# Causal attention: PSUM banks, the probability ring and the Q/K turning schedule rearranged

A Trainium2 kernel in raw Bass, reviewed for correctness before it was run.

## The reference

~~~python
import numpy as np
import jax
import jax.numpy as jnp
def _softmax(x, axis=-1):
    return jax.nn.softmax(x, axis=axis)
def _gelu(x):
    return jax.nn.gelu(x, approximate=True)
def _silu(x):
    return jax.nn.silu(x)
def _sigmoid(x):
    return jax.nn.sigmoid(x)
def _layernorm(x, axis=-1, eps=1e-05):
    m = jnp.mean(x, axis=axis, keepdims=True)
    v = jnp.var(x, axis=axis, keepdims=True)
    return (x - m) / jnp.sqrt(v + eps)
def _scatter_add(tgt, idx, src, axis=0):
    return tgt.at[idx].add(src)
def _segment_sum(src, seg, n):
    return jax.ops.segment_sum(src, seg, n)
kernel_name = 'mk_conv_attn_hybrid_d2_conv_nchw384_r4_2e5aeb'
def setup_inputs(seed: int=0):
    np.random.seed(seed)
    _w = jnp.asarray
    def _rec_inputs():
        import jax
        import jax.numpy as jnp
        _gk = jax.random.key(seed)
        x = -0.0004039 + 1 * jax.random.normal(jax.random.fold_in(_gk, 1), (32, 96, 32, 32), jnp.float32)
        return x
    x = _rec_inputs()
    def _L0_conv_setup():
        import math
        import jax, jax.numpy as jnp
        import numpy as np
        C = 96
        NH = 8
        HD = C // NH
        HIDDEN = int(C * 4.0)
        EPS = 1e-05
        key = jax.random.key(seed)
        ks = jax.random.split(key, 8)
        s = 0.02
        return {'x': jax.random.normal(ks[0], (32, C, 32, 32), dtype=jnp.float32), 'qkv_w': jax.random.normal(ks[1], (C, 3 * C), dtype=jnp.float32) * s, 'proj_w': jax.random.normal(ks[2], (C, C), dtype=jnp.float32) * s, 'proj_b': jnp.zeros((C,), dtype=jnp.float32), 'ln_g': jnp.ones((C,), dtype=jnp.float32), 'ln_b': jnp.zeros((C,), dtype=jnp.float32), 'fc1_w': jax.random.normal(ks[3], (C, HIDDEN), dtype=jnp.float32) * s, 'fc1_b': jnp.zeros((HIDDEN,), dtype=jnp.float32), 'fc2_w': jax.random.normal(ks[4], (HIDDEN, C), dtype=jnp.float32) * s, 'fc2_b': jnp.zeros((C,), dtype=jnp.float32)}
    _L0_conv_all = _L0_conv_setup()
    _L0_conv_in = {k: v for k, v in _L0_conv_all.items() if k in ('qkv_w', 'proj_w', 'proj_b', 'ln_g', 'ln_b', 'fc1_w', 'fc1_b', 'fc2_w', 'fc2_b')}
    del _L0_conv_all
    def _L1_attn_setup():
        import jax, jax.numpy as jnp
        import numpy as np
        N_HEADS = 6
        key = jax.random.key(seed)
        ks = jax.random.split(key, 5)
        B, T, C = (32, 64, 96)
        s = 0.02
        return {'x': jax.random.normal(ks[0], (B, T, C), jnp.float32), 'Wk': jax.random.normal(ks[1], (C, C), jnp.float32) * s, 'Wq': jax.random.normal(ks[2], (C, C), jnp.float32) * s, 'Wv': jax.random.normal(ks[3], (C, C), jnp.float32) * s, 'Wp': jax.random.normal(ks[4], (C, C), jnp.float32) * s, 'bp': jnp.zeros((C,), jnp.float32)}
    _L1_attn_all = _L1_attn_setup()
    _L1_attn_in = {k: v for k, v in _L1_attn_all.items() if k in ('Wk', 'Wq', 'Wv', 'Wp', 'bp')}
    del _L1_attn_all
    def _L1_ffn_setup():
        import jax, jax.numpy as jnp
        import numpy as np
        NUM_GROUPS = 5
        EPS = 1e-05
        QB = 128.0
        def _binarize_weights_groupwise(W):
            n_out = W.shape[0]
            gs = n_out // NUM_GROUPS
            Wb = jnp.zeros_like(W)
            for g in range(NUM_GROUPS):
                wg = W[g * gs:(g + 1) * gs]
                z = wg - wg.mean()
                ste = z + jax.lax.stop_gradient(jnp.sign(z) - z)
                Wb = Wb.at[g * gs:(g + 1) * gs].set(ste)
            return Wb
        def _quantize_activations_groupwise(x):
            n = x.shape[0]
            gs = n // NUM_GROUPS
            xq = jnp.zeros_like(x)
            for g in range(NUM_GROUPS):
                ag = x[g * gs:(g + 1) * gs]
                gamma = jnp.max(jnp.abs(ag))
                xq = xq.at[g * gs:(g + 1) * gs].set(jnp.clip(ag * QB / (gamma + EPS), -QB + EPS, QB - EPS))
            return xq
        def _bitlinear(x, W, b):
            Wb = _binarize_weights_groupwise(W)
            y = jnp.einsum('btc,oc->bto', x, Wb) + b
            return _quantize_activations_groupwise(y)
        key = jax.random.key(seed)
        k1, k2, k3, k4, k5 = jax.random.split(key, 5)
        B, T, C = (10, 512, 96)
        H = 4 * C
        lim1 = 1.0 / np.sqrt(C)
        lim2 = 1.0 / np.sqrt(H)
        x = jax.random.normal(k1, (B, T, C), dtype=jnp.float32)
        W1 = jax.random.uniform(k2, (H, C), minval=-lim1, maxval=lim1, dtype=jnp.float32)
        b1 = jax.random.uniform(k3, (H,), minval=-lim1, maxval=lim1, dtype=jnp.float32)
        W2 = jax.random.uniform(k4, (C, H), minval=-lim2, maxval=lim2, dtype=jnp.float32)
        b2 = jax.random.uniform(k5, (C,), minval=-lim2, maxval=lim2, dtype=jnp.float32)
        return {'x': x, 'W1': W1, 'b1': b1, 'W2': W2, 'b2': b2}
    _L1_ffn_all = _L1_ffn_setup()
    _L1_ffn_in = {k: v for k, v in _L1_ffn_all.items() if k in ('W1', 'b1', 'W2', 'b2')}
    del _L1_ffn_all
    return {'x': x, 'L0_conv_qkv_w': _L0_conv_in['qkv_w'], 'L0_conv_proj_w': _L0_conv_in['proj_w'], 'L0_conv_proj_b': _L0_conv_in['proj_b'], 'L0_conv_ln_g': _L0_conv_in['ln_g'], 'L0_conv_ln_b': _L0_conv_in['ln_b'], 'L0_conv_fc1_w': _L0_conv_in['fc1_w'], 'L0_conv_fc1_b': _L0_conv_in['fc1_b'], 'L0_conv_fc2_w': _L0_conv_in['fc2_w'], 'L0_conv_fc2_b': _L0_conv_in['fc2_b'], 'L1_attn_Wk': _L1_attn_in['Wk'], 'L1_attn_Wq': _L1_attn_in['Wq'], 'L1_attn_Wv': _L1_attn_in['Wv'], 'L1_attn_Wp': _L1_attn_in['Wp'], 'L1_attn_bp': _L1_attn_in['bp'], 'L1_ffn_W1': _L1_ffn_in['W1'], 'L1_ffn_b1': _L1_ffn_in['b1'], 'L1_ffn_W2': _L1_ffn_in['W2'], 'L1_ffn_b2': _L1_ffn_in['b2']}
def reference(x, L0_conv_qkv_w, L0_conv_proj_w, L0_conv_proj_b, L0_conv_ln_g, L0_conv_ln_b, L0_conv_fc1_w, L0_conv_fc1_b, L0_conv_fc2_w, L0_conv_fc2_b, L1_attn_Wk, L1_attn_Wq, L1_attn_Wv, L1_attn_Wp, L1_attn_bp, L1_ffn_W1, L1_ffn_b1, L1_ffn_W2, L1_ffn_b2):
    import jax
    import jax.numpy as jnp
    def _L0_conv_ref(x, qkv_w, proj_w, proj_b, ln_g, ln_b, fc1_w, fc1_b, fc2_w, fc2_b):
        import math
        import jax, jax.numpy as jnp
        import numpy as np
        C = 96
        NH = 8
        HD = C // NH
        HIDDEN = int(C * 4.0)
        EPS = 1e-05
        B, Cc, H, W = x.shape
        L = H * W
        xs = jnp.transpose(x, (0, 2, 3, 1)).reshape(B, L, Cc)
        mu = jnp.mean(xs, axis=-1, keepdims=True)
        var = jnp.mean((xs - mu) ** 2, axis=-1, keepdims=True)
        xn = (xs - mu) / jnp.sqrt(var + EPS) * ln_g + ln_b
        mid = jax.nn.silu(xn @ fc1_w + fc1_b) @ fc2_w + fc2_b
        mid = mid.reshape(B, L, NH, HD).transpose(0, 2, 1, 3)
        qkv = (xs @ qkv_w).reshape(B, L, 3, NH, HD).transpose(2, 0, 3, 1, 4)
        q, k, v = (qkv[0], qkv[1], qkv[2])
        q = q / jnp.linalg.norm(q, axis=-1, keepdims=True)
        k = k / jnp.linalg.norm(k, axis=-1, keepdims=True)
        attn = jnp.einsum('bhld,bhle->bhde', k, v)
        o = 0.5 * v + 1.0 / math.pi * jnp.einsum('bhld,bhde->bhle', q, attn)
        o = o / jnp.linalg.norm(o, axis=-1, keepdims=True)
        o = o + mid
        o = o.transpose(0, 2, 1, 3).reshape(B, L, Cc)
        o = o @ proj_w + proj_b
        return jnp.transpose(o, (0, 2, 1)).reshape(B, Cc, H, W)
    def _L1_attn_ref(x, Wk, Wq, Wv, Wp, bp):
        import jax, jax.numpy as jnp
        import numpy as np
        N_HEADS = 6
        B, T, C = x.shape
        H = N_HEADS
        hs = C // H
        k = (x @ Wk).reshape(B, H, T, hs)
        q = (x @ Wq).reshape(B, H, T, hs)
        v = (x @ Wv).reshape(B, H, T, hs)
        scale = C ** (-0.5)
        wei = jnp.einsum('bhtd,bhsd->bhts', q, k) * scale
        mask = jnp.tril(jnp.ones((T, T), dtype=bool))
        wei = jnp.where(mask, wei, -jnp.inf)
        wei = jax.nn.softmax(wei, axis=-1)
        out = jnp.einsum('bhts,bhsd->bhtd', wei, v).reshape(B, T, C)
        return out @ Wp + bp
    def _L1_ffn_ref(x, W1, b1, W2, b2):
        import jax, jax.numpy as jnp
        import numpy as np
        NUM_GROUPS = 5
        EPS = 1e-05
        QB = 128.0
        def _binarize_weights_groupwise(W):
            n_out = W.shape[0]
            gs = n_out // NUM_GROUPS
            Wb = jnp.zeros_like(W)
            for g in range(NUM_GROUPS):
                wg = W[g * gs:(g + 1) * gs]
                z = wg - wg.mean()
                ste = z + jax.lax.stop_gradient(jnp.sign(z) - z)
                Wb = Wb.at[g * gs:(g + 1) * gs].set(ste)
            return Wb
        def _quantize_activations_groupwise(x):
            n = x.shape[0]
            gs = n // NUM_GROUPS
            xq = jnp.zeros_like(x)
            for g in range(NUM_GROUPS):
                ag = x[g * gs:(g + 1) * gs]
                gamma = jnp.max(jnp.abs(ag))
                xq = xq.at[g * gs:(g + 1) * gs].set(jnp.clip(ag * QB / (gamma + EPS), -QB + EPS, QB - EPS))
            return xq
        def _bitlinear(x, W, b):
            Wb = _binarize_weights_groupwise(W)
            y = jnp.einsum('btc,oc->bto', x, Wb) + b
            return _quantize_activations_groupwise(y)
        h = _bitlinear(x, W1, b1)
        h = jax.nn.gelu(h, approximate=False)
        out = _bitlinear(h, W2, b2)
        return out
    def _gn(v, G=32, eps=1e-05):
        B_, C_, H_, W_ = v.shape
        g = v.reshape(B_, G, C_ // G, H_, W_)
        m = jnp.mean(g, axis=(2, 3, 4), keepdims=True)
        s = jnp.var(g, axis=(2, 3, 4), keepdims=True)
        return ((g - m) / jnp.sqrt(s + eps)).reshape(v.shape)
    def _ln_c(v, eps=1e-06):
        m = jnp.mean(v, axis=1, keepdims=True)
        s = jnp.var(v, axis=1, keepdims=True)
        return (v - m) / jnp.sqrt(s + eps)
    def _ln_t(v, eps=1e-05):
        m = jnp.mean(v, axis=-1, keepdims=True)
        s = jnp.var(v, axis=-1, keepdims=True)
        return (v - m) / jnp.sqrt(s + eps)
    def _to_tokens(v):
        B_, C_, H_, W_ = v.shape
        return v.reshape(B_, C_, H_ * W_).transpose(0, 2, 1)
    def _from_tokens(t, like):
        B_, C_, H_, W_ = like.shape
        return t.transpose(0, 2, 1).reshape(B_, C_, H_, W_)
    x = x + _L0_conv_ref(_gn(x), L0_conv_qkv_w, L0_conv_proj_w, L0_conv_proj_b, L0_conv_ln_g, L0_conv_ln_b, L0_conv_fc1_w, L0_conv_fc1_b, L0_conv_fc2_w, L0_conv_fc2_b)
    t = _to_tokens(x)
    t = t + _L1_attn_ref(_ln_t(t), L1_attn_Wk, L1_attn_Wq, L1_attn_Wv, L1_attn_Wp, L1_attn_bp)
    t = t + _L1_ffn_ref(_ln_t(t), L1_ffn_W1, L1_ffn_b1, L1_ffn_W2, L1_ffn_b2)
    x = _from_tokens(t, x)
    return x
_drawn_inputs = setup_inputs
def setup_inputs(seed=0):
    import zlib
    import numpy as np
    out = dict(_drawn_inputs(seed))
    spreads = {'L0_conv_proj_b': (0.0, 0.1),
     'L0_conv_ln_g': (1.0, 0.6),
     'L0_conv_ln_b': (0.0, 0.8),
     'L0_conv_fc1_b': (0.0, 0.8),
     'L0_conv_fc2_b': (0.0, 0.395),
     'L1_attn_bp': (0.0, 0.1)}
    factors = {'L0_conv_fc1_w': 6.614,
     'L0_conv_fc2_w': 5.674,
     'L1_attn_Wk': 8.0,
     'L1_attn_Wq': 8.0,
     'L1_attn_Wv': 8.0,
     'L1_attn_Wp': 8.0,
     'L1_ffn_b1': 8.0,
     'L1_ffn_b2': 8.0}
    for name, (base, spread) in spreads.items():
        noise = np.random.default_rng([zlib.crc32(name.encode()), seed]).standard_normal(out[name].shape)
        drawn = base * np.exp(spread * noise) if base else spread * noise
        out[name] = jnp.asarray(drawn.astype(out[name].dtype))
    for name, factor in factors.items():
        out[name] = (out[name] * factor).astype(out[name].dtype)
    return out
~~~

## The kernel before

This version passed the check below.

Parts that the change does not touch are left out, as marked.

~~~python
import concourse.bass as bass
from concourse import mybir
from contextlib import ExitStack
import math
FP32 = mybir.dt.float32
BF16 = mybir.dt.bfloat16
U32 = mybir.dt.uint32
ALU = mybir.AluOpType
ACT = mybir.ActivationFunctionType
AX = mybir.AxisListType
BATCH, C, SIDE = 32, 96, 32
L = SIDE * SIDE
P = 128
TILES = L // P
BANK = 512
HIDDEN = 4 * C
CHUNKS = HIDDEN // P
GN_CH = C // 32
LIN_HEADS, LIN_DIM = 8, C // 8
HEADS, HD = 6, C // 6
ROWS = L * C // HD
NHEADS = BATCH * HEADS
PW = 3 * HD // 2
PACK = PW + HD + PW
STACK = 6 * HD
GROUPS = 5
GB = BATCH // GROUPS
QB, QEPS = 128.0, 1e-5
NEG = -1.0e30
def _bcast(ap, axis, n):
# ... lines 31 to 33 left out
    return ap.broadcast_to(shape)
def _above(sem_wait, sem, value):
    if not isinstance(value, int) or value > 0:
        sem_wait(sem, value)
def _constants(nc, ctx):
    def sb(name, shape, dt=FP32):
        return ctx.enter_context(nc.sbuf_tensor(name, shape, dt))
# ... lines 41 to 63 left out
def prepare(nc, w, A):
    ctx = ExitStack()
    with ctx:
        def sb(name, shape, dt=FP32):
            return ctx.enter_context(nc.sbuf_tensor(name, shape, dt))
        def sem(name):
            return ctx.enter_context(nc.semaphore(name))
# ... lines 71 to 96 left out
        bank = [ctx.enter_context(nc.psum_tensor(f"prep{i}", [P, BANK], FP32)) for i in range(8)]
# ... lines 98 to 120 left out
        NLOADS = len(loads)
        MADE = 16
        with nc.Block() as block:
# ... lines 124 to 209 left out
            def _(pe):
# ... lines 211 to 229 left out
                pe.matmul(bank[1][0:C, 0:GROUPS], ones1[:, 0:C], s1[:, :], start=True, stop=True)
                pe.matmul(bank[2][:, 0:GROUPS], ones2[:, :], sp2[:, :], start=True, stop=True).then_inc(products, 1)
def _pipeline(eng, body, items, stages, unroll):
    first = -(-(stages + 2) // unroll) * unroll
# ... lines 234 to 242 left out
    for i in range(last, items + stages - 1):
        peeled(i)
def _dmas(lap, slot, back, slots):
    return (lap + ((slot - back) // slots + 1)) * 16
def conv_block(nc, w, x_in, x1, rows):
    with ExitStack() as ctx:
        def sb(name, shape, dt=FP32):
            return ctx.enter_context(nc.sbuf_tensor("cb_" + name, shape, dt))
        def sem(name):
            return ctx.enter_context(nc.semaphore("cb_" + name))
        X = sb("x", [C, 2, L])
        XR = sb("x_again", [C, 2, L])
        X1 = sb("x1", [C, 2, L])
        XS = sb("xs", [C, 2, L])
        STATS = sb("stats", [C, 2, 6])
        MV = sb("mean_var", [C, 4])
        GS = sb("group_stats", [C, 4])
        GV = sb("group_var", [C, 3])
        QKV = sb("qkv", [P, 2, TILES, 4 * C])
        SQ = sb("squares", [P, TILES, 3 * C])
        NS = sb("norm_sums", [P, TILES, 16])
        NR = sb("norm_roots", [P, 2, TILES, 16])
        VS = sb("var_sums", [P, TILES])
        VR = sb("var_roots", [P, TILES])
        KR = sb("k_scale", [P, TILES, 8])
        XRS = sb("x_scale", [P, TILES])
        KH = sb("k_hat", [P, 2, TILES, C])
        XN = sb("xn", [P, 2, TILES, C])
        QV = sb("q_norm_v", [P, 2, TILES, C])
        O = sb("o", [P, TILES, C])
        OSQ = sb("o_squares", [P, TILES, C])
        OS = sb("o_sums", [P, TILES * 8])
        OR = sb("o_roots", [P, TILES * 8])
        OI = sb("o_scale", [P, TILES * 8])
        OH = sb("o_hat", [P, TILES, C])
        AM = sb("attn_matrix", [C, C])
        MM = sb("query_matrix", [C, C])
        XNT = sb("xn_t", [C, L])
        OHT = sb("o_hat_t", [C, L])
        HT = sb("hidden_t", [P, 2, CHUNKS, L])
        AQKV = sb("a_qkv", [P, 2, TILES, 3 * C])
        ASQ = sb("a_squares", [P, TILES, C])
        AVS = sb("a_var_sums", [P, TILES])
        AVR = sb("a_var_roots", [P, TILES])
        ASC = sb("a_scale", [P, 2, TILES])
        AQK = sb("a_qk", [P, TILES * HEADS, 2, HD])
        AR1 = sb("a_rest", [P, TILES * HEADS, 2, HD])
        PK = sb("packed", [P, 2, TILES * HEADS, PACK], U32)
        def part(slot, n):
            return PK[:, slot, :, :].bitcast(BF16).rearrange("p r (m d) -> p r m d", d=HD)[:, :, n:n + 6:5, :]
        pq, pt, pf, po = (ctx.enter_context(nc.psum_tensor("cb_ps_" + n, [P, 2 * BANK], FP32))
                          for n in ("qkv", "turn", "hidden", "out"))
        KV, M_, G_ = po[0:C, 0:C], po[0:C, C:2 * C], po[0:C, 2 * C:2 * C + 3]
# ... lines 296 to 304 left out
        S = {n: sem(n) for n in names}
        def halves(ps):
            return ps[:, :].rearrange("p (a n) -> p a n", a=2)[:, :, 0:4 * C]
        with nc.Block() as block:
            @block.sync
            def _(sp):
                def body(i, r, lap, on):
                    if on(0):
                        _above(sp.wait_ge, S["xs_ready"], i - 1)
                        sp.dma_start(X[:, r, :], x_in[i]).then_inc(x_loaded[r], 16)
                    if on(3):
                        _above(sp.wait_ge, S["x1_ready"], i - 4)
                        sp.dma_start(XR[:, (r + 1) % 2, :], x_in[i - 3]).then_inc(xr_loaded[(r + 1) % 2], 16)
                    if on(4):
# ... lines 319 to 330 left out
            def _(dve):
                def body(i, r, lap, on):
# ... lines 333 to 336 left out
                    if on(0):
# ... lines 338 to 340 left out
                        dve.wait_ge(S["bn_parts"], 2 * i + 2)
                        _above(dve.wait_ge, S["g_done"], i)
                    if on(2):
                        dve.wait_ge(S["kv_done"], i - 1)
# ... lines 345 to 350 left out
                    if on(3):
# ... lines 352 to 354 left out
                        dve.wait_ge(S["o_roots"], i - 2)
                        _above(dve.wait_ge, S["ohat_ready"], i - 3)
                        dve.reciprocal(OI[:, :], OR[:, :]).then_inc(S["o_scale"], 1)
                    if on(0):
# ... lines 359 to 366 left out
                    if on(5):
                        dve.wait_ge(S["a_roots"], i - 4)
                        _above(dve.wait_ge, S["v_ready"], i - 6)
                        dve.reciprocal(ASC[:, q, :], AVR[:, :]).then_inc(S["a_scale"], 1)
                        dve.wait_ge(S["a_scale"], i - 4)
                        _above(dve.wait_ge, S["rest_ready"], i - 5)
                        dve.tensor_tensor(AQK[:, :, :, :].rearrange("p (t j) s d -> p t (j s d)", j=HEADS),
                                          AQKV[:, q, :, 0:2 * C], _bcast(ASC[:, q, :], 2, 2 * C),
# ... lines 375 to 394 left out
                    if on(3):
                        dve.wait_ge(S["out_done"], i - 2)
                        dve.wait_ge(xr_loaded[q], _dmas(lap, r, 3, 2))
                        _above(dve.wait_ge, x1_stored[q], _dmas(lap, r, 5, 2))
                        _above(dve.wait_ge, S["a_psum"], TILES * (i - 4))
                        dve.scalar_tensor_tensor(out=X1[:, q, :], in0=po[0:C, :], scalar=w["out_bias"][:, 0:1],
                                                 in1=XR[:, q, :], op0=ALU.add, op1=ALU.add).then_inc(S["x1_ready"], 1)
                    if on(2):
                        dve.wait_ge(S["u_done"], i - 1)
                        dve.wait_ge(S["qv_ready"], i - 1)
                        _above(dve.wait_ge, S["ohat_ready"], i - 2)
                        dve.scalar_tensor_tensor(out=O[:, :, :].rearrange("p (a t) c -> p a (t c)", a=2),
                                                 in0=QV[:, r, :, :].rearrange("p (a t) c -> p a (t c)", a=2),
                                                 scalar=0.5, in1=halves(pf), op0=ALU.mult,
                                                 op1=ALU.add).then_inc(S["o_ready"], 1)
                    if on(0):
                        dve.wait_ge(S["gn_std"], i + 1)
                        dve.reciprocal(GV[:, 2:3], GV[:, 1:2]).then_inc(S["gn_scale"], 1)
                        dve.wait_ge(S["gn_scale"], i + 1)
                        _above(dve.wait_ge, S["u_done"], i - 1)
                        dve.tensor_scalar(XS[:, r, :], X[:, r, :], GS[:, 0:1], GV[:, 2:3], ALU.subtract,
                                          ALU.mult).then_inc(S["xs_ready"], 1)
                _pipeline(dve, body, BATCH, 7, 2)
            @block.gpsimd
            def _(pool):
                def body(i, r, lap, on):
                    q = (r + 1) % 2
                    if on(3):
                        pool.wait_ge(S["o_scale"], i - 2)
                        _above(pool.wait_ge, S["oht_psum"], i - 3)
                        pool.tensor_tensor(OH[:, :, :].rearrange("p t (h d) -> p (t h) d", d=LIN_DIM),
                                           O[:, :, :].rearrange("p t (h d) -> p (t h) d", d=LIN_DIM),
                                           _bcast(OI[:, :], 2, LIN_DIM), ALU.mult).then_inc(S["ohat_ready"], 1)
                    if on(5):
                        pool.wait_ge(S["a_scale"], i - 4)
                        _above(pool.wait_ge, rows_stored[q], _dmas(lap, r, 7, 2))
                        v = PK[:, q, :, PW:PW + HD].bitcast(FP32).rearrange("p (t j) d -> p t j d", j=HEADS)
                        pool.tensor_tensor(v, AQKV[:, q, :, 2 * C:3 * C].rearrange("p t (j d) -> p t j d", d=HD),
                                           _bcast(_bcast(ASC[:, q, :], 2, HEADS), 3, HD),
                                           ALU.mult).then_inc(S["v_ready"], 1)
                        pool.wait_ge(S["high_ready"], i - 4)
                        _above(pool.wait_ge, S["low_ready"], i - 5)
                        pool.tensor_tensor(AR1[:, :, :, :], AQK[:, :, :, :], part(q, 0),
                                           ALU.subtract).then_inc(S["rest_ready"], 1)
# ... lines 439 to 445 left out
            def _(act):
                def body(i, r, lap, on):
# ... lines 448 to 451 left out
                    if on(2):
                        act.wait_ge(S["xnt_psum"], i - 1)
                        act.activation(XNT[:, :], pt[0:C, :], ACT.Copy).then_inc(S["xnt_ready"], 1)
                    if on(6):
                        act.wait_ge(S["rest_ready"], i - 5)
                        act.activation(part(r, 1), AR1[:, :, :, :], ACT.Copy).then_inc(S["mid_ready"], 1)
                    if on(5):
                        act.wait_ge(S["a_sums"], i - 4)
# ... lines 460 to 464 left out
                    if on(1):
                        for t in range(TILES):
                            act.wait_ge(S["qkv_psum"], 8 * (i - 1) + t + 1)
                            act.activation(QKV[:, q, t, :], pq[:, (t % 2) * BANK:(t % 2) * BANK + 4 * C],
                                           ACT.Copy).then_inc(S["qkv_copied"], 1)
                        act.wait_ge(S["qkv_copied"], 8 * i)
                        act.activation(SQ[:, :, 2 * C:3 * C], QKV[:, q, :, 3 * C:4 * C],
                                       ACT.Square).then_inc(S["squares"], 1)
                        act.activation(SQ[:, :, 0:2 * C], QKV[:, q, :, 0:2 * C], ACT.Square).then_inc(S["squares"], 1)
                    if on(3):
                        act.wait_ge(S["oht_psum"], i - 2)
                        act.activation(OHT[:, :], pt[0:C, :], ACT.Copy).then_inc(S["oht_ready"], 1)
                    if on(5):
                        act.wait_ge(S["qk_ready"], i - 4)
                        _above(act.wait_ge, rows_stored[q], _dmas(lap, r, 7, 2))
                        act.activation(part(q, 0), AQK[:, :, :, :], ACT.Copy).then_inc(S["high_ready"], 1)
                    if on(0):
                        act.wait_ge(S["gn_var"], i + 1)
# ... lines 483 to 495 left out
                    if on(4):
                        for t in range(TILES):
                            act.wait_ge(S["a_psum"], TILES * (i - 4) + t + 1)
                            if t == 0:
                                _above(act.wait_ge, S["v_ready"], i - 5)
                                _above(act.wait_ge, S["a_sums"], i - 4)
                            act.activation(AQKV[:, r, t, :], pq[:, (t % 2) * BANK:(t % 2) * BANK + 3 * C], ACT.Copy)
                            act.activation(ASQ[:, t, :], pq[:, (t % 2) * BANK + 3 * C:(t % 2) * BANK + 4 * C],
# ... lines 504 to 506 left out
            def _(pe):
# ... lines 508 to 513 left out
                def body(i, r, lap, on):
                    q = (r + 1) % 2
                    if on(2):
                        pe.wait_ge(S["xn_ready"], i - 1)
                        _above(pe.wait_ge, S["oht_ready"], i - 3)
                        for t in range(TILES):
                            mm = pe.transpose(pt[0:C, t * P:(t + 1) * P], XN[:, r, t, :], w["ident"][:, :])
# ... lines 521 to 555 left out
                    if on(2):
                        pe.wait_ge(S["xnt_ready"], i - 1)
                        _above(pe.wait_ge, S["o_ready"], i - 2)
                        hidden(i, 0)
                    if on(3):
                        if on(2):
                            pe.wait_ge(S["m_ready"], i - 1)
                        for a in range(2):
# ... lines 564 to 567 left out
                            if a == 0:
                                pe.wait_ge(S["oht_ready"], i - 2)
                            mm = pe.matmul(po[0:C, half], w["proj"][:, :], OHT[:, half], start=False, stop=True)
                        mm.then_inc(S["out_done"], 1)
                    if on(2):
                        hidden(i, 1)
                        hidden(i, 2)
                    if on(4):
                        for t in range(TILES):
                            if t >= 2:
                                pe.wait_ge(S["a_copied"], 8 * (i - 4) + t - 1)
                            elif on(1):
                                pe.wait_ge(S["qkv_copied"], 8 * (i - 1) + t + 7)
                            elif on(5):
                                pe.wait_ge(S["a_copied"], 8 * (i - 5) + t + 7)
                            pe.matmul(pq[:, (t % 2) * BANK:(t % 2) * BANK + 4 * C], X1[:, r, t * P:(t + 1) * P],
                                      w["w_attn"][:, :], start=True, stop=True).then_inc(S["a_psum"], 1)
                    if on(2):
                        pe.wait_ge(S["m_ready"], i - 1)
                        pe.wait_ge(S["hid_ready"], 6 * (i - 1))
                        for t in range(TILES):
                            c0 = (t // 4) * BANK + (t % 4) * C
                            mm = pe.matmul(pf[:, c0:c0 + C], XS[:, r, t * P:(t + 1) * P], MM[:, :], start=True,
                                           stop=True)
                        mm.then_inc(S["u_done"], 1)
# ... lines 593 to 596 left out
        q0 = kb * P
        units.append([(kb, q0, BANK, 0)])
        rest = L - q0 - BANK
        if rest:
            other = TILES - kb
            units.append([(kb, q0 + BANK, rest, 0), (other, other * P, kb * P, rest)])
    return units
def causal_attention(nc, w, rows, att):
    scale = C ** -0.5
    UNITS = _score_units()
    NU = len(UNITS)
    QUNITS = [(qb, k0, min(BANK, (qb + 1) * P - k0)) for qb in range(TILES)
              for k0 in range(0, (qb + 1) * P, BANK)]
    NQ = len(QUNITS)
    SLOTS = 4
    RING = 3
    QBANKS, KBANKS = 3, 2
    LAG = 2
    VW = 32
    Q_COPIES, K_COPIES = (3, 4), (6, 7)
    QG = P // VW
    with ExitStack() as ctx:
        def sb(name, shape, dt=FP32):
            return ctx.enter_context(nc.sbuf_tensor("at_" + name, shape, dt))
        def pb(name, shape, dt=FP32):
            return ctx.enter_context(nc.psum_tensor("at_ps_" + name, shape, dt))
        def sem(name):
            return ctx.enter_context(nc.semaphore("at_" + name))
        ST = sb("stacks", [P, SLOTS, TILES, PW + PACK + PW], U32)
        V = sb("v", [P, SLOTS, TILES, VW])
        QT = sb("q_t", [P, SLOTS, L], BF16)
        KT = sb("k_t", [P, SLOTS, L], BF16)
        MX = sb("unit_max", [P, TILES, 2])
        NM = sb("neg_max", [P, TILES])
        MP = sb("max_parts", [P, TILES, 32], BF16)
        PR = sb("probs", [P, RING, BANK])
        RC = sb("recip", [P, TILES])
        ONE = sb("one", [P, 1, 1])
        OT = sb("out_t", [P, 2 * P])
        AT = sb("att", [P, SLOTS, TILES, HD])
        pq = pb("queries", [P, QBANKS, BANK])
        pk = pb("keys", [P, KBANKS, BANK])
        pv = pb("values", [P, BANK])
        turned = pb("turn", [P, L], BF16)
        po = pb("out", [P, BANK])
        out_t = pv[:, 0:2 * P]
        out_ps = po[:, 0:2 * P].rearrange("p (t d) -> p t d", d=VW)
        loaded = [sem(f"loaded{i}") for i in range(SLOTS)]
        stored = [sem(f"stored{i}") for i in range(SLOTS)]
        names = ("set_up zeros_set one_set max_set parts_set spread q_turned k_turned q_ready k_ready q_scores unit_max head_max "
                 "max_high max_parts max_turned max_ready k_scores probs values out_copied out_turned recip out_ready").split()
        S = {n: sem(n) for n in names}
        src = rows.rearrange("b l (j n) -> (b l j) n", n=PACK).rearrange("(h t p) n -> h p t n", t=TILES, p=P)
        dst = att.rearrange("b l (j d) -> (b l j) d", d=HD).rearrange("(h t p) d -> h p t d", t=TILES, p=P)
        def k_stack(slot):
            return ST[:, slot, :, 0:2 * PW].bitcast(BF16)
        def q_stack(slot):
            return ST[:, slot, :, 2 * PW + HD:4 * PW + HD].bitcast(BF16)
        with nc.Block() as block:
            @block.sync
            def _(sp):
                def body(i, r, lap, on):
                    if on(0):
                        _above(sp.wait_ge, S["k_turned"], i - SLOTS + 1)
                        _above(sp.wait_ge, S["spread"], i - SLOTS + 1)
                        sp.dma_start(ST[:, r, :, PW:PW + PACK], src[i]).then_inc(loaded[r], 16)
                    if on(5):
                        q = (r - 5) % SLOTS
                        sp.wait_ge(S["out_ready"], i - 4)
                        sp.dma_start(dst[i - 5], AT[:, q, :, :]).then_inc(stored[q], 16)
                _pipeline(sp, body, NHEADS, 6, SLOTS)
                for r in range(SLOTS):
                    sp.wait_ge(stored[r], 16 * (NHEADS // SLOTS))
            @block.gpsimd
            def _(pool):
                pool.memset(V[:, :, :, HD:VW], 0.0).then_inc(S["zeros_set"], 1)
                pool.wait_ge(S["zeros_set"], 1)
                pool.memset(V[:, :, :, HD:HD + 1], 1.0)
                pool.memset(ONE[:, :, :], 1.0).then_inc(S["one_set"], 1)
                pool.wait_ge(S["one_set"], 1)
                def body(i, r, lap, on):
                    if on(0):
                        pool.wait_ge(loaded[r], _dmas(lap, r, 0, SLOTS))
                        _above(pool.wait_ge, S["values"], NU * (i - SLOTS + 1))
                        v = ST[:, r, :, 2 * PW:2 * PW + HD].bitcast(FP32)
                        pool.tensor_tensor(V[:, r, :, 0:HD], v, ONE[:, :, :].broadcast_to([P, TILES, HD]), ALU.mult)
                        ks, qs = k_stack(r), q_stack(r)
                        pool.tensor_copy(ks[:, :, 0:2 * HD], ks[:, :, 3 * HD:5 * HD])
                        pool.tensor_copy(ks[:, :, 2 * HD:3 * HD], ks[:, :, 3 * HD:4 * HD])
                        pool.tensor_copy(qs[:, :, 3 * HD:4 * HD], qs[:, :, HD:2 * HD])
                        high = qs[:, :, 0:HD].rearrange("p t (m d) -> p t m d", m=1)
                        pool.tensor_copy(qs[:, :, 4 * HD:6 * HD].rearrange("p t (m d) -> p t m d", m=2),
                                         high.broadcast_to([P, TILES, 2, HD])).then_inc(S["spread"], 1)
                _pipeline(pool, body, NHEADS, 5, SLOTS)
            @block.tensor
            def _(pe):
                pe.wait_ge(S["set_up"], 2)
                def turn_q(i, r):
                    pe.wait_ge(S["spread"], i + 1)
                    _above(pe.wait_ge, S["max_ready"], i - 1)
                    for t in range(TILES):
                        mm = pe.transpose(turned[0:STACK, t * P:(t + 1) * P], q_stack(r)[:, t, :], w["ident_bf"][:, :])
                    mm.then_inc(S["q_turned"], 1)
                def turn_k(i, r):
                    pe.wait_ge(S["q_ready"], 2 * i + 2)
                    for t in range(TILES):
                        mm = pe.transpose(turned[0:STACK, t * P:(t + 1) * P], k_stack(r)[:, t, :], w["ident_bf"][:, :])
                    mm.then_inc(S["k_turned"], 1)
                def turn_max(h, last):
                    pe.wait_ge(S["max_parts"], h + 1)
                    if not last:
                        pe.wait_ge(S["k_ready"], 2 * h + 4)
                    for t in range(TILES):
                        mm = pe.transpose(turned[96:128, t * P:(t + 1) * P], MP[:, t, :], w["ident_bf"][:, :])
                    mm.then_inc(S["max_turned"], 1)
                def turn_out(h):
                    pe.wait_ge(S["out_copied"], h + 1)
                    _above(pe.wait_ge, S["out_ready"], h)
                    for a in range(2):
                        mm = pe.transpose(po[:, a * P:(a + 1) * P], OT[:, a * P:(a + 1) * P], w["ident"][:, :])
                    mm.then_inc(S["out_turned"], 1)
                def query_scores(h, slot, u):
                    qb, k0, n = QUNITS[u]
                    if u == 0:
                        pe.wait_ge(S["q_ready"], 2 * h + 2)
                        pe.wait_ge(S["k_ready"], 2 * h + 2)
                    _above(pe.wait_ge, S["unit_max"], NQ * h + u - QBANKS + 1)
                    diag = k0 + n == (qb + 1) * P
                    mm = pe.matmul(pq[:, u % QBANKS, 0:n], QT[0:STACK, slot, qb * P:(qb + 1) * P],
                                   KT[0:STACK, slot, k0:k0 + n], start=True, stop=True)
                    if diag:
                        mm = pe.matmul(pq[:, u % QBANKS, n - P:n], w["ident_bf"][:, :], w["mask_queries"][:, :],
                                       start=False, stop=True, skip_group_check=True)
                    mm.then_inc(S["q_scores"], 1)
                def key_scores(h, slot, u):
                    if u == 0:
                        pe.wait_ge(S["max_ready"], h + 1)
                    _above(pe.wait_ge, S["probs"], NU * h + u - KBANKS + 1)
                    for kb, q0, n, c0 in UNITS[u]:
                        diag = q0 == kb * P
                        mm = pe.matmul(pk[:, (slot * NU + u) % KBANKS, c0:c0 + n], KT[:, slot, kb * P:(kb + 1) * P],
                                       QT[:, slot, q0:q0 + n], start=True, stop=True)
                        if diag:
                            mm = pe.matmul(pk[:, (slot * NU + u) % KBANKS, c0:c0 + P], w["ident_bf"][:, :], w["mask_keys"][:, :],
                                           start=False, stop=True, skip_group_check=True)
                    mm.then_inc(S["k_scores"], 1)
                def values(h, slot, u):
                    pe.wait_ge(S["probs"], NU * h + u + 1)
                    if u == 0:
                        _above(pe.wait_ge, S["out_copied"], h)
                    for kb, q0, n, c0 in UNITS[u]:
                        for b in range(n // P):
                            qb = q0 // P + b
                            row, col = VW * (qb % QG), P * (qb // QG)
                            mm = pe.matmul(out_t[row:row + VW, col:col + P], V[:, slot, kb, :],
                                           PR[:, u % RING, c0 + b * P:c0 + (b + 1) * P],
                                           start=(u == 0 and b < QG), stop=True, skip_group_check=True)
                    mm.then_inc(S["values"], 1)
                def body(i, r, lap, on):
                    nq = 0
                    for u in range(NU):
                        if u == 1 and on(3):
                            turn_max(i - 3, not on(2))
                        if on(2):
                            want = -(-NQ * (u + 1) // NU)
                            while nq < want:
                                query_scores(i - 2, (r - 2) % SLOTS, nq)
                                nq += 1
                        back = 3 if u >= LAG else 4
                        if on(back):
                            key_scores(i - back, (r - back) % SLOTS, (u - LAG) % NU)
                        back = 3 if u >= 2 * LAG else 4
                        if on(back):
                            values(i - back, (r - back) % SLOTS, (u - 2 * LAG) % NU)
                        if u == 3 and on(1):
                            turn_q(i - 1, (r - 1) % SLOTS)
                        if u == 5 and on(4):
                            turn_out(i - 4)
                        if u == 6 and on(1):
                            turn_k(i - 1, (r - 1) % SLOTS)
                _pipeline(pe, body, NHEADS, 5, SLOTS)
            @block.scalar
            def _(act):
                def body(i, r, lap, on):
                    q = (r - 1) % SLOTS
                    for u in range(NU):
                        back = 3 if u >= LAG else 4
                        if on(back):
                            v = (u - LAG) % NU
                            act.wait_ge(S["k_scores"], NU * (i - back) + v + 1)
                            _above(act.wait_ge, S["values"], NU * (i - back) + v - RING + 1)
                            act.activation(PR[:, v % RING, :], pk[:, ((r - back) % SLOTS * NU + v) % KBANKS, :], ACT.Exp,
                                           scale=scale).then_inc(S["probs"], 1)
                        if u in Q_COPIES and on(1):
                            half = slice(Q_COPIES.index(u) * BANK, (Q_COPIES.index(u) + 1) * BANK)
                            act.wait_ge(S["q_turned"], i)
                            act.activation(QT[0:STACK, q, half], turned[0:STACK, half], ACT.Copy).then_inc(S["q_ready"], 1)
                        if u in K_COPIES and on(1):
                            half = slice(K_COPIES.index(u) * BANK, (K_COPIES.index(u) + 1) * BANK)
                            act.wait_ge(S["k_turned"], i)
                            act.activation(KT[0:STACK, q, half], turned[0:STACK, half], ACT.Copy).then_inc(S["k_ready"], 1)
                _pipeline(act, body, NHEADS, 5, SLOTS)
            @block.vector
            def _(dve):
                dve.memset(MX[:, :, :], -3.0e38).then_inc(S["max_set"], 1)
                dve.memset(MP[:, :, :], 0.0).then_inc(S["parts_set"], 1)
                dve.memset(KT[96:128, :, :], 0.0).then_inc(S["set_up"], 1)
                dve.wait_ge(S["set_up"], 1)
                dve.memset(KT[96:98, :, :], 1.0).then_inc(S["set_up"], 1)
                dve.wait_ge(S["max_set"], 1)
                dve.wait_ge(S["parts_set"], 1)
                def body(i, r, lap, on):
                    for u, (qb, k0, n) in enumerate(QUNITS):
                        if on(2):
                            dve.wait_ge(S["q_scores"], NQ * (i - 2) + u + 1)
                            dve.tensor_reduce(MX[:, qb, k0 // BANK:k0 // BANK + 1], pq[:, u % QBANKS, 0:n], AX.X,
                                              ALU.max).then_inc(S["unit_max"], 1)
                        if u == 1 and on(3):
                            dve.wait_ge(S["max_turned"], i - 2)
                            dve.tensor_copy(QT[96:128, (r - 3) % SLOTS, :], turned[96:128, :]
                                            ).then_inc(S["max_ready"], 1)
                        if u == 6 and on(4):
                            dve.wait_ge(S["values"], NU * (i - 3))
                            dve.tensor_copy(OT[:, :], out_t).then_inc(S["out_copied"], 1)
                        if u == 9 and on(4):
                            dve.wait_ge(S["out_turned"], i - 3)
                            dve.reciprocal(RC[:, :], out_ps[:, :, HD]).then_inc(S["recip"], 1)
                            dve.wait_ge(S["recip"], i - 3)
                            _above(dve.wait_ge, stored[r], _dmas(lap, r, 8, SLOTS))
                            dve.tensor_tensor(AT[:, r, :, :], out_ps[:, :, 0:HD], _bcast(RC[:, :], 2, HD),
                                              ALU.mult).then_inc(S["out_ready"], 1)
                    if on(2):
                        dve.wait_ge(S["unit_max"], NQ * (i - 1))
                        dve.tensor_reduce(NM[:, :], MX[:, :, :], AX.X, ALU.max, negate=True).then_inc(S["head_max"], 1)
                        dve.wait_ge(S["head_max"], i - 1)
                        _above(dve.wait_ge, S["max_turned"], i - 2)
                        dve.tensor_copy(MP[:, :, 0], NM[:, :]).then_inc(S["max_high"], 1)
                        dve.wait_ge(S["max_high"], i - 1)
                        dve.tensor_tensor(MP[:, :, 1], NM[:, :], MP[:, :, 0],
                                          ALU.subtract).then_inc(S["max_parts"], 1)
                _pipeline(dve, body, NHEADS, 5, SLOTS)
def project_and_ffn(nc, w, att, x1, y_out):
    LIMIT = QB - QEPS
    REST = BATCH - GROUPS * GB
    with ExitStack() as ctx:
        def sb(name, shape, dt=FP32):
            return ctx.enter_context(nc.sbuf_tensor("ff_" + name, shape, dt))
        def sem(name):
            return ctx.enter_context(nc.semaphore("ff_" + name))
        AR = sb("att_rows", [P, 2, TILES, C])
        X1 = sb("x1", [C, 2, L])
        AT = sb("att_t", [C, L])
        X2 = sb("x2", [C, GB, L])
        SQ = sb("squares", [P, TILES, C])
        VS = sb("var_sums", [P, TILES])
        VR = sb("var_roots", [P, TILES])
        SCALE = sb("scale", [P, TILES])
        XN = sb("xn", [P, 2, TILES, C])
        XNT = sb("xn_t", [C + 1, L])
        Y1 = sb("hidden", [P, GB, CHUNKS, L])
        Y2 = sb("ffn", [C, GB, L])
        OUT = sb("out", [C, 2, L])
        G1, G2 = sb("max1", [P, GB * CHUNKS]), sb("max2", [C, GB])
        ROW = sb("row_of_ones", [1, P])
        M1, M2 = sb("group_max1", [P, 4]), sb("group_max2", [C, 4])
        pt, py, pc, pf = (ctx.enter_context(nc.psum_tensor("ff_ps_" + n, [P, 2 * BANK], FP32))
                          for n in ("turn", "out", "centred", "hidden"))
        xc = pc[:, :].rearrange("p (a n) -> p a n", a=2)[:, :, 0:4 * C]
        a_loaded = [sem(f"att_loaded{i}") for i in range(2)]
# ... lines 866 to 870 left out
        S = {n: sem(n) for n in names}
# ... lines 872 to 878 left out
        with nc.Block() as block:
            @block.sync
            def _(sp):
# ... lines 882 to 885 left out
                def body(g, n, size):
                    for j in range(GB):
                        if not first(g):
                            sp.wait_ge(S["out_ready"], n(j + 1) - GB)
                            sp.dma_start(y_out[n(j) - GB], OUT[:, j % 2, :]).then_inc(stored[j % 2], 16)
                        if size == GB:
# ... lines 892 to 982 left out
            def _(act):
                def body(g, n, size):
                    full = size == GB
                    for j in range(size + 2):
                        if full and j >= 2:
                            act.wait_ge(S["xn_turned"], n(j - 1))
                            act.activation(XNT[0:C, :], pt[0:C, :], ACT.Copy).then_inc(S["xnt_ready"], 1)
                        if j < size:
                            act.wait_ge(S["att_turned"], n(j + 1))
                            act.activation(AT[:, :], pt[0:C, :], ACT.Copy).then_inc(S["att_copied"], 1)
                        if full and 1 <= j <= size:
                            act.wait_ge(S["xc_done"], n(j))
# ... lines 995 to 1019 left out
            def _(dve):
# ... lines 1021 to 1032 left out
                def body(g, n, size):
# ... lines 1034 to 1039 left out
                    def output(j):
# ... lines 1041 to 1045 left out
                        dve.scalar_tensor_tensor(out=OUT[:, j % 2, :], in0=Y2[:, j, :], scalar=-LIMIT,
                                                 in1=X2[:, j, :], op0=ALU.max, op1=ALU.add
                                                 ).then_inc(S["out_ready"], 1)
                    if not first(g):
                        group_scale(g - 1, n(0), "y2_max", G2, M2, "max2", "all_max2", "scale2")
                        dve.wait_ge(S["scale2"], 2 * g)
                    for j in range(max(size + 2, GB)):
# ... lines 1053 to 1066 left out
                        if j < size:
                            dve.wait_ge(S["y_done"], n(j + 1))
                            if not first(g):
                                dve.wait_ge(S["out_ready"], n(j + 1) - GB)
                            dve.wait_ge(x_loaded[j % 2], (g * (GB // 2) + (j // 2 + 1)) * 16)
                            dve.scalar_tensor_tensor(out=X2[:, j, :], in0=py[0:C, :], scalar=w["bp"][:, 0:1],
# ... lines 1073 to 1093 left out
def build(nc, A, out):
    x1 = nc.dram_tensor("x_after_conv", [BATCH, C, L], FP32, kind="Internal").ap()
    rows = nc.dram_tensor("qkv_rows", [BATCH, L, HEADS * PACK], U32, kind="Internal").ap()
    att = nc.dram_tensor("attention_rows", [BATCH, L, C], FP32, kind="Internal").ap()
# ... lines 1098 to 1105 left out
_INS = ['x', 'L0_conv_qkv_w', 'L0_conv_proj_w', 'L0_conv_proj_b', 'L0_conv_ln_g', 'L0_conv_ln_b',
        'L0_conv_fc1_w', 'L0_conv_fc1_b', 'L0_conv_fc2_w', 'L0_conv_fc2_b', 'L1_attn_Wk', 'L1_attn_Wq',
        'L1_attn_Wv', 'L1_attn_Wp', 'L1_attn_bp', 'L1_ffn_W1', 'L1_ffn_b1', 'L1_ffn_W2', 'L1_ffn_b2']
def kernel(**inputs):
# ... lines 1110 to 1115 left out
    for name in _INS:
        a = _np.ascontiguousarray(inputs[name])
        arrays[f"in_{name}_dram"] = a
        args[name] = nc.dram_tensor(f"in_{name}_dram", a.shape, _mybir.dt.from_np(a.dtype), kind="ExternalInput").ap()
    out = nc.dram_tensor("out_0_dram", (BATCH, C, SIDE, SIDE), _mybir.dt.from_np(_np.dtype("float32")),
# ... lines 1121 to 1125 left out
~~~

## The change

The change gives the key scores a third PSUM bank and the probabilities a fourth ring slot, so that TensorE can run further ahead of the exponentials. The bank for this comes from putting the output transpose into the same bank as the bf16 Q, K and max transposes, seen through a bitcast. Each of the Q and K evacuations becomes a single 1024-column ScalarE copy. The waits are rewritten so that the four users of the shared bank take turns, and `turn_k` and the final division move to other steps of the trip to fit.

~~~diff
--- before.py
+++ after.py
@@ -608,13 +608,12 @@
     QUNITS = [(qb, k0, min(BANK, (qb + 1) * P - k0)) for qb in range(TILES)
               for k0 in range(0, (qb + 1) * P, BANK)]
     NQ = len(QUNITS)
     SLOTS = 4
-    RING = 3
-    QBANKS, KBANKS = 3, 2
+    RING = 4
+    QBANKS, KBANKS = 3, 3
     LAG = 2
     VW = 32
-    Q_COPIES, K_COPIES = (3, 4), (6, 7)
     QG = P // VW
     with ExitStack() as ctx:
         def sb(name, shape, dt=FP32):
             return ctx.enter_context(nc.sbuf_tensor("at_" + name, shape, dt))
@@ -636,12 +635,12 @@
         AT = sb("att", [P, SLOTS, TILES, HD])
         pq = pb("queries", [P, QBANKS, BANK])
         pk = pb("keys", [P, KBANKS, BANK])
         pv = pb("values", [P, BANK])
-        turned = pb("turn", [P, L], BF16)
-        po = pb("out", [P, BANK])
+        bank = pb("turn", [P, BANK])
+        turned = bank[:, :].bitcast(BF16)
         out_t = pv[:, 0:2 * P]
-        out_ps = po[:, 0:2 * P].rearrange("p (t d) -> p t d", d=VW)
+        out_ps = bank[:, 0:2 * P].rearrange("p (t d) -> p t d", d=VW)
         loaded = [sem(f"loaded{i}") for i in range(SLOTS)]
         stored = [sem(f"stored{i}") for i in range(SLOTS)]
         names = ("set_up zeros_set one_set max_set parts_set spread q_turned k_turned q_ready k_ready q_scores unit_max head_max "
                  "max_high max_parts max_turned max_ready k_scores probs values out_copied out_turned recip out_ready").split()
@@ -696,31 +695,41 @@
                     _above(pe.wait_ge, S["max_ready"], i - 1)
                     for t in range(TILES):
                         mm = pe.transpose(turned[0:STACK, t * P:(t + 1) * P], q_stack(r)[:, t, :], w["ident_bf"][:, :])
                     mm.then_inc(S["q_turned"], 1)
-                def turn_k(i, r):
-                    pe.wait_ge(S["q_ready"], 2 * i + 2)
+                def turn_k(i, r, out_turned):
+                    if out_turned:
+                        pe.wait_ge(S["out_ready"], i - 2)
+                    else:
+                        pe.wait_ge(S["q_ready"], i + 1)
                     for t in range(TILES):
                         mm = pe.transpose(turned[0:STACK, t * P:(t + 1) * P], k_stack(r)[:, t, :], w["ident_bf"][:, :])
                     mm.then_inc(S["k_turned"], 1)
                 def turn_max(h, last):
                     pe.wait_ge(S["max_parts"], h + 1)
                     if not last:
-                        pe.wait_ge(S["k_ready"], 2 * h + 4)
+                        pe.wait_ge(S["k_ready"], h + 2)
+                    else:
+                        pe.wait_ge(S["out_ready"], h - 1)
                     for t in range(TILES):
                         mm = pe.transpose(turned[96:128, t * P:(t + 1) * P], MP[:, t, :], w["ident_bf"][:, :])
                     mm.then_inc(S["max_turned"], 1)
-                def turn_out(h):
+                def turn_out(h, q_turned, max_turned):
                     pe.wait_ge(S["out_copied"], h + 1)
-                    _above(pe.wait_ge, S["out_ready"], h)
+                    if q_turned:
+                        pe.wait_ge(S["q_ready"], h + 4)
+                    elif max_turned:
+                        pe.wait_ge(S["max_ready"], h + 2)
+                    else:
+                        pe.wait_ge(S["out_ready"], h)
                     for a in range(2):
-                        mm = pe.transpose(po[:, a * P:(a + 1) * P], OT[:, a * P:(a + 1) * P], w["ident"][:, :])
+                        mm = pe.transpose(bank[:, a * P:(a + 1) * P], OT[:, a * P:(a + 1) * P], w["ident"][:, :])
                     mm.then_inc(S["out_turned"], 1)
                 def query_scores(h, slot, u):
                     qb, k0, n = QUNITS[u]
                     if u == 0:
-                        pe.wait_ge(S["q_ready"], 2 * h + 2)
-                        pe.wait_ge(S["k_ready"], 2 * h + 2)
+                        pe.wait_ge(S["q_ready"], h + 1)
+                        pe.wait_ge(S["k_ready"], h + 1)
                     _above(pe.wait_ge, S["unit_max"], NQ * h + u - QBANKS + 1)
                     diag = k0 + n == (qb + 1) * P
                     mm = pe.matmul(pq[:, u % QBANKS, 0:n], QT[0:STACK, slot, qb * P:(qb + 1) * P],
                                    KT[0:STACK, slot, k0:k0 + n], start=True, stop=True)
@@ -748,9 +757,9 @@
                         for b in range(n // P):
                             qb = q0 // P + b
                             row, col = VW * (qb % QG), P * (qb // QG)
                             mm = pe.matmul(out_t[row:row + VW, col:col + P], V[:, slot, kb, :],
-                                           PR[:, u % RING, c0 + b * P:c0 + (b + 1) * P],
+                                           PR[:, (slot * NU + u) % RING, c0 + b * P:c0 + (b + 1) * P],
                                            start=(u == 0 and b < QG), stop=True, skip_group_check=True)
                     mm.then_inc(S["values"], 1)
                 def body(i, r, lap, on):
                     nq = 0
@@ -770,11 +779,11 @@
                             values(i - back, (r - back) % SLOTS, (u - 2 * LAG) % NU)
                         if u == 3 and on(1):
                             turn_q(i - 1, (r - 1) % SLOTS)
                         if u == 5 and on(4):
-                            turn_out(i - 4)
-                        if u == 6 and on(1):
-                            turn_k(i - 1, (r - 1) % SLOTS)
+                            turn_out(i - 4, on(1), on(3))
+                        if u == 7 and on(1):
+                            turn_k(i - 1, (r - 1) % SLOTS, on(4))
                 _pipeline(pe, body, NHEADS, 5, SLOTS)
             @block.scalar
             def _(act):
                 def body(i, r, lap, on):
@@ -784,18 +793,17 @@
                         if on(back):
                             v = (u - LAG) % NU
                             act.wait_ge(S["k_scores"], NU * (i - back) + v + 1)
                             _above(act.wait_ge, S["values"], NU * (i - back) + v - RING + 1)
-                            act.activation(PR[:, v % RING, :], pk[:, ((r - back) % SLOTS * NU + v) % KBANKS, :], ACT.Exp,
+                            slot_unit = (r - back) % SLOTS * NU + v
+                            act.activation(PR[:, slot_unit % RING, :], pk[:, slot_unit % KBANKS, :], ACT.Exp,
                                            scale=scale).then_inc(S["probs"], 1)
-                        if u in Q_COPIES and on(1):
-                            half = slice(Q_COPIES.index(u) * BANK, (Q_COPIES.index(u) + 1) * BANK)
+                        if u == 3 and on(1):
                             act.wait_ge(S["q_turned"], i)
-                            act.activation(QT[0:STACK, q, half], turned[0:STACK, half], ACT.Copy).then_inc(S["q_ready"], 1)
-                        if u in K_COPIES and on(1):
-                            half = slice(K_COPIES.index(u) * BANK, (K_COPIES.index(u) + 1) * BANK)
+                            act.activation(QT[0:STACK, q, :], turned[0:STACK, :], ACT.Copy).then_inc(S["q_ready"], 1)
+                        if u == 7 and on(1):
                             act.wait_ge(S["k_turned"], i)
-                            act.activation(KT[0:STACK, q, half], turned[0:STACK, half], ACT.Copy).then_inc(S["k_ready"], 1)
+                            act.activation(KT[0:STACK, q, :], turned[0:STACK, :], ACT.Copy).then_inc(S["k_ready"], 1)
                 _pipeline(act, body, NHEADS, 5, SLOTS)
             @block.vector
             def _(dve):
                 dve.memset(MX[:, :, :], -3.0e38).then_inc(S["max_set"], 1)
@@ -817,9 +825,9 @@
                                             ).then_inc(S["max_ready"], 1)
                         if u == 6 and on(4):
                             dve.wait_ge(S["values"], NU * (i - 3))
                             dve.tensor_copy(OT[:, :], out_t).then_inc(S["out_copied"], 1)
-                        if u == 9 and on(4):
+                        if u == 8 and on(4):
                             dve.wait_ge(S["out_turned"], i - 3)
                             dve.reciprocal(RC[:, :], out_ps[:, :, HD]).then_inc(S["recip"], 1)
                             dve.wait_ge(S["recip"], i - 3)
                             _above(dve.wait_ge, stored[r], _dmas(lap, r, 8, SLOTS))
~~~

## The check

The check is the build for the chip, then a run in the instruction-level simulator with its race detector on. The run must end, and the outputs must be finite and agree with the reference within bounds. The ways it can end:

A. it passes
B. a data race: two accesses to the same memory (SBUF, PSUM or DRAM) that nothing orders, a PSUM bank conflict among them
C. a semaphore race: a wait that different increments can meet, or an increment or clear that is not ordered with a wait and can change what the wait sees
D. deadlock or hang: instructions wait on each other for ever, whether the build finds the cycle, the simulator stops, or the run times out
E. NaN or inf turns up in an output or on the way
F. wrong values: finite, but they differ from the reference by more than the check allows
G. a read of memory that was never written or still holds another tile's data, or an access out of bounds
H. the build refuses the kernel: no space, an operand or instruction that the hardware rules do not allow, or a check of the builder such as low-precision accumulation
I. the chip stops the program with an error

## The review, before the run

Sizes: `NU` = 9 (4608 causal columns / 512), `NQ` = 12, `NHEADS` = 192, `SLOTS` = 4. PSUM use is 3 + 3 + 1 + 1 = 8 banks, as before. `PR` grows from 6 KiB to 8 KiB per partition, which is small.

**Shared bank.** This place deserves the least trust. The Trainium skill's PSUM page says that two engines on one bank and quadrant collide even when both only read, so every hand-over must be closed. In trip i the PE order is `turn_max(i-3)` at u=1, `turn_q(i-1)` at u=3, `turn_out(i-4)` at u=5 and `turn_k(i-1)` at u=7.
- `turn_max` waits `k_ready >= h + 2` = i-1, so K copies of heads 0..i-2 are done. That includes the copy from the previous trip.
- `turn_q` waits `max_ready` >= i-2, which covers max copies through head i-3.
- `turn_out` waits `q_ready >= h + 4` = i, the Q copy of this trip.
- `turn_k` waits `out_ready` >= (i-1)-2 = i-3, the DVE reads of head i-4.

These waits form a full ring. PE is in order, so dropping the old `out_ready >= h` in steady state is covered by the previous trip's `turn_k`.

**Fill.**
- Trip 1: `turn_k(0)` waits `q_ready >= 1`.
- Trip 2: `turn_q(1)` has no max wait, but `query_scores(0, ..., 0)` at u=0 already waited `k_ready >= 1`.
- Trip 3: on(4) is false, so `turn_k(2)` waits `q_ready >= 3`.
- Trip 4: `turn_out(0)` waits `q_ready >= 4` and `turn_k(3)` waits `out_ready >= 1`.

**Drain.**
- Trip 193: `turn_max(190)` waits `k_ready >= 192`, the total. `turn_out(189)` waits `max_ready >= 191`.
- Trip 194: `turn_max(191, True)` waits `out_ready >= 190`, and heads 0..189 are 190. `turn_out(190)` waits `max_ready >= 192`.
- Trip 195: `turn_out(191)` waits `out_ready >= 191`.

All are reachable and exact.

**Counts.** `q_ready` and `k_ready` now rise once per head. All consumers (`query_scores`, `turn_k`, `turn_max`, `turn_out`) use the single-count form; no `2 * h` wait remains. Each semaphore has one incrementing engine.

**Deadlock.**
- `turn_out` at PE u=5 needs the DVE copy at its u=6. That needs query unit 6, issued at PE u=4, and `values(i-4, 8)`, issued at PE u=3.
- `turn_k` at PE u=7 needs DVE u=8, which first reduces query unit 8. That unit was issued at PE u=6.
- Query units 9 and 10 need reductions through 6 and 7 only, so PE reaches `turn_k` without needing DVE past u=8.
- ScalarE's Q copy follows exp unit 1 (scores at PE u=3, before `turn_q`). Its K copy follows exp unit 5 (scores at PE u=7, before `turn_k`).
- Stores and loads in SP look back several heads and add no cycle.

**Rings.** `(slot * NU + u) % KBANKS`: 9 divides by 3, so the bank order is continuous. `key_scores` waits until exp of unit g-3 is done. `(slot * NU + u) % RING`: 36 % 4 = 0, so the four-slot wrap is seamless. ScalarE and PE use the same expression with the same slot. Exp of unit g waits `values` >= g-3, so the reader of unit g-4 has finished. `PR` and `pk` are safe.

**QT/KT reuse.** Head i-1 overwrites head i-5. ScalarE waited for `k_scores` of (i-5, 8) in the previous trip, before either copy.

**Shapes and dtype.** `bank[:, :].bitcast(BF16)` gives [128, 1024], the shape of the old `turned`. Transposes still see bf16 in and out; fp32 transposes write columns 0..255, which `out_ps` spans in full. Transposes overwrite, so mixed widths leave no stale sum. A PSUM bitcast is new in the code shown, a small build or simulator risk. One 1024-column bf16 copy reads exactly one bank.

**DVE.** Moving the division from u=9 to u=8 leaves `RC`, `AT` and `OT` ordering unchanged: `OT` is rewritten only after the earlier `out_turned` wait. Arithmetic is unchanged.

Chances: A 89%, B 3%, C 1%, D 2%, E 0.5%, F 1.5%, G 1%, H 1.5%, I 0.5%.

Forecast: A

## The result

The version passed the check.

## Which parts matter

Each of these was run through the same check:

- the change without its part at lines 721 to 722 (from `pe.wait_ge(S["q_ready"], 2 * h + 2)`) of the kernel before: deadlocked ("DeadlockException: Deadlock detected! / simulate(): machine quiescent with 30 timeline(s) still parked — deadlock: /   core 0 I-3682: parked on SemWait { wait: SyncWait { sync_type: semaphore, id: 175, ant_name: Some("at_k_turned"), wait_mode: sem_ge_imm, wait_value: Some(2), wait_reg: None }, receive_overhead_ns: 0 }")

## Why

The rewrite holds because two sets of numbers moved together: the counts behind `q_ready` and `k_ready`, and the order in which four users take the shared bank.

**Counts.** ScalarE used to copy Q and K in two halves, giving two increments per head. It now makes one copy and one increment per head. The waits in `query_scores` became `pe.wait_ge(S["q_ready"], h + 1)` and `pe.wait_ge(S["k_ready"], h + 1)`.

The run with only that pair left at `2 * h + 2` deadlocked. In code order:
- In trip 1, PE runs `turn_q(0)` and `turn_k(0)`. ScalarE makes one Q copy and one K copy, so both semaphores reach 1.
- In trip 2, PE meets `query_scores` for head 0 at u=0, where the old wait asks for 2. `turn_q(1)` stands at u=3 and `turn_k(1)` at u=7 of the same trip, behind that wait.
- ScalarE's second Q copy stands at u=3 of its trip 2, behind `act.wait_ge(S["q_turned"], i)` with i = 2.

PE therefore waits for ScalarE's second Q copy, and that copy waits for a `turn_q` which PE has not reached. The printed wait, `at_k_turned` at 2, is a follower. It fits SP's trip 5, where `i - SLOTS + 1` = 2. ScalarE also has a wait for that value in its trip 2, at u=7, but it is held earlier, at u=3. The holder of `k_turned` is PE's `turn_k(1)`.

**The shared bank.** In steady trip i, PE is in order and each new user waits for the reader of the one before:
- `turn_max(i-3)` waits `k_ready >= i-1`, the K copy of trip i-1.
- `turn_q(i-1)` waits `max_ready >= i-2`, the DVE copy of this trip's max.
- `turn_out(i-4)` waits `q_ready >= i`, this trip's Q copy.
- `turn_k(i-1)` waits `out_ready >= i-3`, this trip's division.

The branches close the ends. In trip 2 no max has been turned yet, and `turn_q(1)` is safe because `query_scores` has already waited `k_ready >= 1`. In trip 194 `turn_max(191, True)` waits `out_ready >= 190`, exactly heads 0 to 189. In trip 195 `turn_out(191)` waits `out_ready >= 191`. Had `turn_k` always waited on `q_ready`, it could have overwritten `out_ps` while DVE read it (not run).

**Rings.** A head has nine units: 36 blocks of 128 columns, 512 per unit. Nine is not a multiple of four, so the old index `u % RING` with four slots would have put unit 8 of one head and unit 0 of the next both in slot 0. The wait `- RING + 1` would not have kept them apart (not run). `(slot * NU + u) % RING` runs on without a break, since 36 is a multiple of four. Both the writer and the reader of `PR` use it. Three `pk` banks divide nine.

**Mixed widths in one bank.** The Trainium skill's "PSUM — Partial Sum Buffer" page says a transpose of 1- or 2-byte elements overwrites and never adds. The flag of the fp32 transpose is not printed. The earlier version reused `po` for every head and passed, so that transpose does not add onto old data in the simulator.

**Not settled.** Only the `query_scores` pair was left out in a run. No run removes any single bank hand-over, and none shows what the extra bank and slot gain in time.

## On a chip

The skill's PSUM page says the chip neither stalls nor arbitrates when two engines meet in one bank and quadrant: it reports an error and can return wrong data, reads against reads included. With PE, ScalarE and DVE sharing one bank, keeping them apart there rests on the semaphore waits and PE's program order, and nothing shown ran it on a chip.

## The review in hindsight

The forecast was right. The one step that a run bears on directly was "All consumers (`query_scores`, `turn_k`, `turn_max`, `turn_out`) use the single-count form; no `2 * h` wait remains", and the run that keeps one such pair deadlocks. Tracing the shared bank through fill, steady state and drain settled the other large risk. In particular, the review saw that `turn_q(1)` in trip 2 has no max wait and is covered by the `k_ready` wait inside `query_scores`, a wait that `query_scores` also needs for its operands.

One statement was thinner than the rest: "Transposes overwrite, so mixed widths leave no stale sum". The rule cited under Why covers 1- and 2-byte elements only. For the fp32 transposes in the simulator it follows from the earlier version, which reused `po` for every head and passed; the review did not say so.

## What to carry to other kernels

When several increments per item are merged into one, list every wait on that semaphore and rescale all of them. One pair left at the old scale deadlocked this kernel, and the printed deadlock line named a semaphore further down the chain. When several users are moved into one PSUM bank, write their order for a steady trip, for each fill trip and for each drain trip, and name the wait that closes each hand-over. On the chip, as said above, even two reads by different engines collide when they meet in one bank and quadrant.
